# A change to a kernel

A Trainium2 kernel in raw Bass. Each change is traced through the code before it is run; then its result is given, and at the end why.

## The inputs

From the reference program:

~~~python
kernel_name = 'mk_adj_preln_d4_adj_r2_58a23c'
~~~

The reference program's inputs, by name, type and shape:

~~~text
x: float32 [8, 2048, 64]
adj: int32 [2048, 2048]
L0_gnn_W: float32 [64, 64]
L0_gnn_a: float32 [128, 1]
L0_gnn_gamma: float32 [2048]
L0_gnn_beta: float32 [2048]
L1_gnn_Wh: float32 [4, 64, 64]
L1_gnn_bh: float32 [4, 64]
L1_gnn_Wo: float32 [64, 256]
L1_gnn_bo: float32 [64]
L1_gnn_gamma: float32 [64]
L1_gnn_beta: float32 [64]
L2_gnn_weight: float32 [64, 64]
L2_gnn_query: float32 [64, 64]
L2_gnn_key_p: float32 [64, 64]
L3_gnn_W: float32 [64, 64]
L3_gnn_a: float32 [128, 1]
~~~

## The kernel

This version passes the check below. Parts that the changes do not touch are left out, as marked.

~~~python
import concourse.bass as bass
from concourse import mybir
from contextlib import ExitStack
F32 = mybir.dt.float32
F16 = mybir.dt.float16
I32 = mybir.dt.int32
ALU = mybir.AluOpType
ACT = mybir.ActivationFunctionType
AX = mybir.AxisListType
P = 128
B, N, D = 8, 2048, 64
NT = N // P
E = B * D
# ... lines 14 to 16 left out
DK = float(N) ** 0.5
NL = 16
RW = D + 2
# ... lines 20 to 22 left out
SLOTS = [BY_RANK[PLACE_OF.index(t)] for t in range(NT)]
NU = 5
UNITS = [dict(heads=1, w=RW, slope=0.2, factor=1.0 / DK, add=True),
# ... lines 26 to 28 left out
         dict(heads=1, w=RW, slope=0.2, factor=1.0, add=True)]
NRB = 4
LATE = 3
ROWBUF = [max(SLOTS[i::NRB]) * RW * B for i in range(NRB)]
# ... lines 33 to 35 left out
NSC = 3
NHR = 4
NPS = 4
JOB_AT = [0, NT, NT * (HEADS + 1), NT * (HEADS + 2), NT * (HEADS + 3)]
def job(u, t, h=0):
    return JOB_AT[u] + UNITS[u]["heads"] * t + h
def chunks(t):
    K = SLOTS[t]
    n = -(-K // CHUNK)
    return [(K * c // n, K * (c + 1) // n - K * c // n) for c in range(n)]
def act_part(u, n):
    return max(1, n // 4) if UNITS[u]["add"] else n // 3 if u in (1, 2) else n // 2
# ... lines 48 to 50 left out
def count_chunks():
    act = 0
    for u, un in enumerate(UNITS):
        for t in range(NT):
            if un["add"]:
                act += 1
            else:
                for h in range(un["heads"]):
                    for c, (_, n) in enumerate(chunks(t)):
                        CHUNK_OF[u, t, h, c] = len(CHUNK_OF)
                        act += act_part(u, n) > 0
# ... lines 62 to 77 left out
FAR_UNITS = ([dict(layer=0, keys=0, values=0, own=0, w=RW, slope=0.2, factor=1.0 / DK, add=True)]
             + [dict(layer=1, keys=h, values=h, own=h, w=D, slope=None, factor=1.0, add=False)
                for h in range(HEADS)]
             + [dict(layer=1, keys=H2, values=H2, own=None, w=D, slope=None, factor=1.0, add=False)]
             + [dict(layer=2, keys=0, values=1, own=2, w=D, slope=0.01, factor=1.0, add=False)]
             + [dict(layer=3, keys=0, values=0, own=0, w=RW, slope=0.2, factor=1.0, add=True)])
PROJ = [(1, RW), (HEADS, D), (3, D), (1, RW)]
# ... lines 85 to 89 left out
    return 16 * len(range(slot, 4 * NT * (layer + 1), NST))
def far_steps(u):
# ... lines 92 to 104 stand in the diff
    tabs = [nc.dram_tensor(f"tab{l}", (PROJ[l][0] * N, B * PROJ[l][1]), F32, kind="Internal").ap() for l in range(4)]
    h1_rows = nc.dram_tensor("h1_rows", (N, E), F32, kind="Internal").ap()
# ... lines 107 to 109 left out
    tables = [tabs[0], h1_rows, h2_table, h3_rows, tabs[3]]
    owns = [None] + [nc.dram_tensor(f"own{u}", (N, E if u < 4 else B * RW), F32, kind="Internal").ap()
                     for u in range(1, NU)]
    ctx = ExitStack()
    with ctx:
        def sb(name, shape, dt=F32):
            return ctx.enter_context(nc.sbuf_tensor(name, shape, dt))
        def sem(name):
            return ctx.enter_context(nc.semaphore(name))
# ... lines 119 to 122 left out
            def take(width):
                at[0] += width
                assert at[0] <= big_w, at[0]
                return big[:, at[0] - width:at[0]]
            return take
        X = big[:, 0:NT * E].rearrange("p (t e) -> p t e", t=NT)
        take = taker(NT * E)
# ... lines 130 to 141 left out
        nstage = take(NPS * 4 * RW).rearrange("p (s e) -> p s e", s=NPS)
# ... lines 143 to 152 left out
        take = taker(NT * E)
        adjt = take(3 * N).bitcast(I32).rearrange("p (s n) -> p s n", s=3)
        masks = [take(N // 2).bitcast(F16) for _ in range(4)]\
            + [beyond[:, i * N // 2:(i + 1) * N // 2].bitcast(F16) for i in range(2)]
# ... lines 157 to 163 stand in the diff
        classes, classi = take(NV), take(NV).bitcast(I32)
        wload = take(16 * D)
        lists = take(NT * NL).rearrange("p (t k) -> p t k", t=NT)
        ones = take(P)
# ... lines 168 to 176 left out
        take = taker(NT * E)
        far_H = take(NT * E).rearrange("p (t e) -> p t e", t=NT)
        far_out = take(NT * E).rearrange("p (t e) -> p t e", t=NT)
        far_rows = [take(NT * RW) for _ in range(3)]
# ... lines 181 to 190 left out
        WB = [sb("WB0", [P, 1, 2, RW]), sb("WB1", [P, HEADS, 2, D]), sb("WB2", [P, 3, 2, D]),
              sb("WB3", [P, 1, 2, RW])]
# ... lines 193 to 217 left out
        def bank(i, n=1):
            return PS[:, i * 512:(i + n) * 512]
# ... lines 220 to 224 left out
        BACK_BANK = 3
# ... lines 226 to 233 left out
        w_in = sem("w_in")
        iota_made = sem("iota_made")
# ... lines 236 to 242 stand in the diff
        rank_summed = sem("rank_summed")
        rank_taken = sem("rank_taken")
# ... lines 245 to 277 left out
        half_stored = [sem(f"half_stored{i}") for i in range(NPS)]
        pair_scattered = [sem(f"pair_scattered{i}") for i in range(2)]
        half_projected = sem("half_projected")
        half_staged = sem("half_staged")
# ... lines 282 to 357 left out
        def over_d(ap, n):
            return ap.unsqueeze(2).to_broadcast([P, n, D])
        def feature(r):
            return rows64[:, r, :].unsqueeze(1).to_broadcast([P, B, D])
        def width(u):
            return UNITS[u]["w"] * B
        def rows_of(u, t):
            return rowbuf[t % NRB][:, 0:SLOTS[t] * width(u)].rearrange("p (k e) -> p k e", e=width(u))
        def scores(u, t):
            nh, K = UNITS[u]["heads"], SLOTS[t]
            return sc[:, t % NSC, 0:nh * K * B].rearrange("p (h k b) -> p h k b", h=nh, k=K)
# ... lines 369 to 373 left out
        def rows_free(engine, g):
            if g >= NRB:
                u, t = divmod(g - NRB, NT)
                if UNITS[u]["add"]:
# ... lines 378 to 381 left out
        def rows_written(pool, u):
            if u == 0:
                for i in range(NPS):
                    pool.wait_ge(half_stored[i], 16 * (2 * NT // NPS))
# ... lines 386 to 391 left out
        def own_written(sp, u):
            if u == 4:
                for i in range(NPS):
                    sp.wait_ge(half_stored[i], 16 * (2 * NT // NPS) * 2)
# ... lines 396 to 407 left out
        def table_far(u, tab):
            if tab == H2:
                return h2_table
            return tabs[FAR_UNITS[u]["layer"]][tab * N:(tab + 1) * N, :]
# ... lines 412 to 414 left out
        def load_far(sp, u):
# ... lines 416 to 418 left out
            with sp.Fori(0, B) as b:
                sp.wait_ge(far_summed, NT * (B * u + b) + 1)
                for to, tab in zip(far_rows, (un["keys"], un["values"], queries)):
                    rows = table_far(u, tab).rearrange("(t p) (b c) -> p t b c", p=P, b=B)
                    sp.dma_start(to[:, 0:NT * w].rearrange("p (t c) -> p t c", t=NT).unsqueeze(2),
# ... lines 424 to 428 left out
        def load_weights(engine, i):
# ... lines 430 to 435 left out
                             L1_Wo.rearrange("o (h d) -> o h d", h=HEADS)).then_inc(w_in, 16)
            engine.dma_start(wload[D:P, (8 + i) * D:(9 + i) * D], L3_W).then_inc(w_in, 16)
# ... lines 438 to 443 stand in the diff
                sp.dma_start(abc[:, 0, :], L0_a.rearrange("a o -> (a o)").partition_broadcast(P)).then_inc(w_in, 16)
                sp.dma_start(abc[:, 1, :], L3_a.rearrange("a o -> (a o)").partition_broadcast(P)).then_inc(w_in, 16)
                for i, v in enumerate([L1_bo, L1_gamma, L1_beta]):
                    sp.dma_start(rows64[:, i, :], v.partition_broadcast(P)).then_inc(w_in, 16)
            for c in range(NT):
# ... lines 449 to 470 stand in the diff
            sp.dma_start(SI[:, :, :], by_place[:, :, 2 * E:]).then_inc(info_loaded, 16)
            def near():
                def load_self(u, t):
                    if 0 <= t < NT:
                        rows_free(sp, NT * u + t)
                        sp.dma_start(rowbuf[t % NRB][:, 0:width(u)], owns[u][t * P:(t + 1) * P, :])\
                          .then_inc(self_loaded[t % NRB], 16)
                def store_h(l, t):
                    if 0 <= t < NT:
                        k = NT * (0, 0, 2)[l] + t
                        sp.wait_ge(h_made, NT * (l - 1) + t + 1)
                        sp.dma_start(owns[2 * l - 1][t * P:(t + 1) * P, :], hring[:, k % NHR, :])\
                          .then_inc(hrow_stored[k % NHR], 16)
                def store_h2(t):
                    if 0 <= t < NT:
                        sp.wait_ge(h2_out, t + 1)
                        sp.dma_start(owns[2][t * P:(t + 1) * P, :], hring[:, (NT + t) % NHR, :])\
                          .then_inc(hrow_stored[(NT + t) % NHR], 16)
                def load_rows(i):
                    for j, to in enumerate((X, H0)):
                        sp.dma_start(to[:, 4 * i:4 * i + 4, :], by_place[:, 4 * i:4 * i + 4, j * E:(j + 1) * E])\
# ... lines 492 to 497 left out
                for u in range(NU):
# ... lines 499 to 508 left out
                    else:
                        for m in range(NT + 10):
# ... lines 511 to 516 left out
                            if u == 3:
                                store_halves(3, m - 6)
# ... lines 519 to 522 left out
            def far_away():
                def store(layer, t):
                    ng, w = PROJ[layer]
                    for q in range(4):
                        m = 4 * (NT * layer + t) + q
                        to = tabs[layer][0:ng * N, :].rearrange("(g t p) e -> t p g e", g=ng, p=P)
                        sp.wait_ge(staged, m + 1)
                        sp.dma_start(to[t, :, :, 2 * q * w:2 * (q + 1) * w],
# ... lines 531 to 533 left out
                for i in range(NPS):
                    sp.wait_ge(half_stored[i], 16 * (2 * NT // NPS))
                for t in range(NT):
                    sp.dma_start(X[:, t, :].rearrange("p (b d) -> p b d", b=B),
# ... lines 538 to 553 left out
                for b in range(B):
                    sp.dma_start(out[b, :, :].rearrange("(t p) d -> p t d", p=P),
                                 X[:, 0:NT, b * D:(b + 1) * D]).then_inc(out_stored, 16)
# ... lines 557 to 564 left out
        def _(pool):
            pool.memset(ident[:, :], 0.0).then_inc(ident_made, 1)
            pool.memset(ones[:, :], 1.0).then_inc(ident_made, 1)
# ... lines 568 to 571 left out
            pool.iota(classi, pattern=[[-1, NV]], base=NV - 1, channel_multiplier=0).then_inc(iota_made, 1)
# ... lines 573 to 576 left out
            pool.memset(averaging[D:P, D:P], 1.0 / D).then_inc(consts_made, 1)
            pool.wait_ge(ident_made, 3)
            pool.wait_ge(consts_made, 3)
# ... lines 580 to 589 stand in the diff
                                   pattern=[[1, P if q == 4 else E]], channel_multiplier=-1).then_inc(triangle_made, 1)
            for c in range(NT):
# ... lines 592 to 595 left out
                pool.tensor_tensor(own_bits[:, c, :], mine, ident[:, :], ALU.mult).then_inc(own_found, 1)
# ... lines 597 to 605 left out
            def near():
# ... lines 607 to 621 left out
                def centre(l, t):
                    if 0 <= t < NT:
# ... lines 624 to 626 left out
                        pool.tensor_tensor(bd(norm_rows(l, t)), bd(X[:, t, :]), over_d(stats[:, 1, v], B), ALU.subtract)\
                            .then_inc(centred, 1)
                def weigh(u, t, h):
                    if 0 <= t < NT:
                        g, S, rows = NT * u + t, scores(u, t), rows_of(u, t)
# ... lines 632 to 634 left out
                        for c, (k, n) in enumerate(chunks(t)):
# ... lines 636 to 638 left out
                            n -= act_part(u, n)
                            for j in range(n):
                                ins = pool.tensor_tensor(bd(wbuf[:, i % NWB, j, :]), bd(rows[:, k + j, :]),
                                                         over_d(S[:, h, k + j, :], B), ALU.mult)
                            ins.then_inc(pool_weighed, 1)
                def finish2(m):
                    t = m - 5
                    if 0 <= t < NT:
                        pool.wait_ge(o_scaled, t + 1)
                        pool.tensor_tensor(bd(no[:, t % 4, :]), bd(no[:, t % 4, :]), feature(1), ALU.mult)\
                            .then_inc(o_affine, 1)
                def put_rows(u, t):
                    if 0 <= t < NT:
                        if u == 4:
                            at = 2 * t % NPS
                            pool.wait_ge(half_staged, 2 * (NT + t) + 2)
                            rows, to = nstage[:, at:at + 2, :].rearrange("p i e -> p (i e)"), pair_scattered[t % 2]
                        else:
                            pool.wait_ge(*((h_made, t + 1), (h2_out, t + 1), (h_made, NT + t + 1))[u - 1])
                            rows, to = hring[:, t % NHR, :], hrow_scattered[t % NHR]
                        pool.indirect_dma_start(out=tables[u], out_offset=bass.IndirectOffsetOnAxis(ap=node[:, t, :], axis=0),
                                                in_=rows, in_offset=None).then_inc(to, 16)
                def put_back(t):
                    if 0 <= t < NT:
                        pool.wait_ge(x_final, t + 1)
                        pool.indirect_dma_start(out=finished, out_offset=bass.IndirectOffsetOnAxis(ap=node[:, t, :], axis=0),
                                                in_=X[:, t, :], in_offset=None).then_inc(put_in_order, 16)
                def add_beta(t):
                    pool.wait_ge(x_added, t + 1)
                    pool.tensor_tensor(bd(X[:, t, :]), bd(X[:, t, :]), feature(2), ALU.add).then_inc(beta_added, 1)
# ... lines 669 to 704 left out
            def far_away():
                def centre(layer, t):
                    if layer < 3 and 0 <= t < NT:
                        n, v = NT * layer + t, slice(B * t, B * (t + 1))
                        pool.wait_ge(mean_made, n + 1)
                        pool.tensor_tensor(bd(far_H[:, t, :]), bd(X[:, t, :]), over_d(stats[:, 1, v], B), ALU.subtract)\
                            .then_inc(centred, 1)
                def finish(u, i):
# ... lines 713 to 724 left out
                    if u == HEADS + 1 and 3 <= i <= NT + 2:
# ... lines 726 to 728 left out
                        pool.tensor_tensor(bd(o), bd(o), over_d(ln[:, 1, (t % 2) * B:(t % 2 + 1) * B], B), ALU.mult)\
                            .then_inc(z_affine, 1)
                        pool.wait_ge(z_affine, 3 * t + 1)
                        pool.tensor_tensor(bd(o), bd(o), feature(1), ALU.mult).then_inc(z_affine, 1)
# ... lines 733 to 735 left out
                        pool.tensor_tensor(X[:, t, :], o, X[:, t, :], ALU.add).then_inc(x1_made, 1)
# ... lines 737 to 756 left out
        def _(act):
# ... lines 758 to 791 left out
            def take_turned(to):
# ... lines 793 to 795 left out
                act.activation(to, turn_bank(k), ACT.Copy).then_inc(turn_freed, 1)
            def halves(l, t, parts):
                if 0 <= t < NT:
                    for q in parts:
                        m = 2 * (NT * (l // 3) + t) + q
                        act.wait_ge(half_projected, m + 1)
                        if m >= NPS:
                            act.wait_ge(half_stored[m % NPS], 16 * (m // NPS))
# ... lines 804 to 806 left out
                        act.activation(nstage[:, m % NPS, :], b[:, 0:4 * RW], ACT.Copy).then_inc(half_staged, 1)
            def rows_step(s):
                halves(0, s - 5, (0, 1))
                t = s - 5
                if 0 <= t < NT:
                    act.wait_ge(h0_back, t + 1)
                    act.activation(XH[t][:, E:2 * E], bank(BACK_BANK), ACT.Copy).then_inc(xh_made, 1)
                if s == RANK_STEP + 1:
                    act.wait_ge(tiles_counted, 1)
                    act.activation(counts, bank(BACK_BANK), ACT.Copy).then_inc(counts_made, 1)
# ... lines 817 to 827 left out
                if 0 <= t < NT:
                    act.wait_ge(xvar_made, t + 1)
                    if t >= 4:
                        act.wait_ge(h0_made, t - 3)
                    act.activation(rT[:, t % 4, :], bank(7), ACT.Ln, bias=epsc[:, 0:1]).then_inc(xvar_logged, 1)
                    act.wait_ge(xvar_logged, t + 1)
# ... lines 834 to 840 stand in the diff
                    rows_step(s)
            for s in range(sum(len(v) for v in STEPS_WITH.values()), NT + 6):
                rows_step(s)
            def near():
# ... lines 845 to 865 left out
                def exp(u, t):
                    if 0 <= t < NT:
                        act.wait_ge(scored, NT * u + t + 1)
                        S = sc[:, t % NSC, 0:UNITS[u]["heads"] * SLOTS[t] * B]
                        act.activation(S, S, ACT.Exp).then_inc(exped, 1)
                def weigh(u, t, h):
                    if 0 <= t < NT:
                        g, S, rows = NT * u + t, scores(u, t), rows_of(u, t)
# ... lines 874 to 876 left out
                        for c, (k, n) in enumerate([(0, SLOTS[t])] if UNITS[u]["add"] else chunks(t)):
                            a = act_part(u, n)
                            if not UNITS[u]["add"] and a and CHUNK_OF[u, t, h, c] >= NWB:
                                act.wait_ge(chunk_summed, CHUNK_OF[u, t, h, c] - NWB + 1)
                            for j in range(n - a, n):
                                for b in range(B):
                                    row = rows[:, k + j, :].rearrange("p (b c) -> p b c", b=B)[:, b, 0:D]
                                    to = row if UNITS[u]["add"] else \
                                        wbuf[:, CHUNK_OF[u, t, h, c] % NWB, j, b * D:(b + 1) * D]
                                    ins = act.activation(to, row, ACT.Copy, scale=S[:, h, k + j, b:b + 1])
# ... lines 887 to 1089 left out
        def _(pe):
# ... lines 1091 to 1106 left out
                pe.matmul(pps[1 + h % 2][:, h * D:(h + 1) * D], wload[lo:lo + D, (4 + 2 * hh) * D:(6 + 2 * hh) * D],
                          wload[lo:lo + D, (4 + 2 * hh) * D:(5 + 2 * hh) * D], start=True, stop=True)
# ... lines 1109 to 1115 stand in the diff
                                   start=True, stop=True)
                mm.then_inc(tiles_counted, 1)
                pe.wait_ge(counts_made, 1)
                pe.matmul(bank(BACK_BANK), before, onehot, start=True, stop=False)
                for q in range(4):
                    mm = pe.matmul(bank(BACK_BANK), counts[:, q * P:(q + 1) * P], later[:, q, :], start=False, stop=(q == 3))
# ... lines 1122 to 1125 left out
            def turn(to, rows):
                for q in range(4):
                    mm = pe.transpose(to[:, q * P:(q + 1) * P], rows[:, q * P:(q + 1) * P], ident[:, :])
# ... lines 1129 to 1135 left out
            def half(l, t, q, hT_):
                m = 2 * (NT * (l // 3) + t) + q
                b = bank(4 + q) if l == 0 else bank(7 - 6 * q)
                if t >= 1:
                    pe.wait_ge(half_staged, m - 1)
                for i in range(2):
                    mm = pe.matmul(b[:, i * 2 * RW:(i + 1) * 2 * RW], hT_[:, (2 * q + i) * P:(2 * q + i + 1) * P],
# ... lines 1143 to 1147 left out
            for s in range(NT + 5):
# ... lines 1149 to 1164 left out
                if 0 <= t < NT:
# ... lines 1166 to 1172 left out
                    if s == RANK_STEP + 1:
                        pe.wait_ge(rank_taken, 1)
                    turn(bank(BACK_BANK), h0T[:, t % 4, :]).then_inc(h0_back, 1)
                if s == RANK_STEP:
# ... lines 1177 to 1180 left out
            pe.matmul(bank(7)[:, 0:1], ones, small[:, 15, 0:1], start=True, stop=True).then_inc(bad_summed, 1)
            def near():
                def add_up(u, t, h=0):
                    if u == 1:
                        to = bank(2 * (job(1, t, h) % 2))
                    elif UNITS[u]["add"]:
                        to = bank(t % 4)
                    else:
                        to = bank(t % 2 if u == 2 else 0)
                    if UNITS[u]["add"]:
# ... lines 1191 to 1193 left out
                        K = SLOTS[t]
                        for k in range(K):
                            mm = pe.matmul(to.rearrange("p (b d) -> p b d", b=B), ident[:, :],
                                           rows[:, k, :].rearrange("p (b c) -> p b c", b=B)[:, :, 0:D],
                                           start=(k == 0), stop=(k == K - 1))
                        mm.then_inc(summed, 1)
                    else:
                        parts = chunks(t)
                        if u == 2:
                            pe.matmul(to.rearrange("p (b d) -> p b d", b=B), ident[:, :], feature(0), start=True, stop=False)
                        for c, (_, n) in enumerate(parts):
                            i, a = CHUNK_OF[u, t, h, c], act_part(u, n)
# ... lines 1206 to 1208 left out
                            for k in range(n):
                                first, last = c == 0 and k == 0, c == len(parts) - 1 and k == n - 1
                                if u == 2:
                                    mm = pe.matmul(to, ident[:, :], wbuf[:, i % NWB, k, :], start=False, stop=last)
                                else:
                                    for q in range(4):
                                        mm = pe.matmul(to[:, q * P:(q + 1) * P], wbuf[:, i % NWB, k, q * P:(q + 1) * P],
# ... lines 1216 to 1240 left out
                pe.wait_ge(half_staged, 2 * NT)
# ... lines 1242 to 1322 left out
            def far_away():
# ... lines 1324 to 1362 left out
                def attend_far(u):
                    un = FAR_UNITS[u]
                    w, kw = un["w"], 2 if un["add"] else D
                    keys, values, queries = (r[:, 0:NT * w].rearrange("p (t c) -> p t c", t=NT) for r in far_rows)
# ... lines 1367 to 1370 left out
                    with pe.Fori(0, B) as b:
# ... lines 1372 to 1378 left out
                        with pe.Fori(0, NT) as t:
# ... lines 1380 to 1391 left out
                            for c in range(NT):
                                mm = pe.matmul(tps[0][:, 0:D], far_pT[:, c * P:(c + 1) * P], values[:, c, 0:D],
# ... lines 1394 to 1411 left out
        def _(dve):
            done = [order_done, 0]
            def run(ins):
                done[1] += 1
                ins.then_inc(done[0], 1)
                dve.wait_ge(done[0], done[1])
            def tell(ins, to, value):
                ins.then_inc(to, 1)
                dve.wait_ge(to, value)
            deg, clamped, rank, place1, place = (small[:, i, :] for i in (0, 2, 3, 4, 1))
# ... lines 1422 to 1424 left out
            run(dve.memset(epsc[:, :], EPS))
            for s in (far_summed, far_bias_made, far_scored):
# ... lines 1427 to 1433 stand in the diff
                dve.wait_ge(w_copied, 2)
                for i in range(2):
                    lo, hi = i * D, (i + 1) * D
                    for l, wb in enumerate((WB[0], WB[3])):
                        for to, half in ((D, 1), (D + 1, 0)):
                            run(dve.tensor_tensor(wtmp[lo:hi, :], wb[lo:hi, 0, i, 0:D],
                                                  abc[lo:hi, l, half * D:(half + 1) * D], ALU.mult))
                            ins = dve.tensor_reduce(wb[lo:hi, 0, i, to:to + 1], wtmp[lo:hi, :], AX.X, ALU.add)
# ... lines 1442 to 1445 left out
            def tell_classes():
                dve.wait_ge(mask_made, NT)
                run(dve.tensor_scalar(clamped, deg, float(NV - 1), None, ALU.min))
                hot = onehot.rearrange("p (v t) -> p v t", v=NV)
                tell(dve.tensor_tensor(hot, clamped.unsqueeze(1).to_broadcast([P, NV, NT]),
# ... lines 1451 to 1459 stand in the diff
                    if further:
                        run(dve.tensor_scalar(tmp, rank, float(P * r), float(P * further), ALU.is_ge, ALU.mult))
                        run(dve.tensor_tensor(place, place, tmp, ALU.add))
                tell(dve.tensor_copy(placei[:, :], place), place_made, 1)
            def find_caps():
                run(dve.memset(cap, float(BY_RANK[-1])))
                for t in range(NT - 1):
                    if BY_RANK[t] > BY_RANK[t + 1]:
                        run(dve.tensor_scalar(tmp, rank, float(P * (t + 1)), float(BY_RANK[t] - BY_RANK[t + 1]),
                                              ALU.is_lt, ALU.mult))
                        run(dve.tensor_tensor(cap, cap, tmp, ALU.add))
            def end_row(t):
# ... lines 1472 to 1474 left out
                tell(dve.scalar_tensor_tensor(h0T[:, t % 4, :], bank(C_BANK[t % 3]), 0.0, rT[:, t % 4, :], ALU.max, ALU.mult),
                     h0_made, t + 1)
            for c in range(NT):
                dve.wait_ge(own_cleared, c + 1)
                tell(dve.tensor_tensor(ranked, masks[c % len(masks)], codes, ALU.mult), mask_used, c + 1)
                for q in range(4):
                    run(dve.max(cand[:, 0, q * 8:(q + 1) * 8], ranked[:, q * (N // 4):(q + 1) * (N // 4)]))
                run(dve.max(lists[:, c, 0:8], cand[:, 0, :]))
                run(dve.match_replace(cand[:, 1, :], lists[:, c, 0:8], cand[:, 0, :], 0.0))
# ... lines 1484 to 1494 stand in the diff
                        run(dve.memset(xi[:, :, 2 + NL:3 + NL], 0.0))
                if c == RANKED_AFTER:
                    tell_classes()
                for part, (lo, hi) in enumerate(INFO_PARTS):
                    if c == hi - 1:
                        xi = XI[0] if part == 0 else XI[1][:, lo - 7:hi - 7, :]
                        run(dve.tensor_scalar(valid[:, lo:hi, :], lists[:, lo:hi, :], 0.0, None, ALU.is_gt))
                        run(dve.tensor_scalar(lists[:, lo:hi, :], lists[:, lo:hi, :], -1.0, 0.0, ALU.add, ALU.max))
# ... lines 1503 to 1512 stand in the diff
            run(dve.tensor_reduce(nvalid, valid[:, :, :], AX.X, ALU.add))
            run(dve.tensor_tensor(bad, deg, cap, ALU.is_gt))
# ... lines 1515 to 1518 left out
            tell(dve.tensor_reduce(allbad, bad, AX.X, ALU.add), bad_made, 1)
# ... lines 1520 to 1522 left out
            def near():
                done[:] = [after_order, 0]
                dve.wait_ge(info_loaded, 16)
                def row_mean(l, s):
                    if 0 <= s < NT:
                        n, v = NT * (l - 1) + s, slice(B * s, B * (s + 1))
                        run(dve.tensor_reduce(stats[:, 0, v], bd(X[:, s, :]), AX.X, ALU.add))
                        tell(dve.tensor_scalar(stats[:, 1, v], stats[:, 0, v], 1.0 / D, None, ALU.mult), mean_made, n + 1)
                def variance(l, s):
                    if 0 <= s < NT:
                        n, v = NT * (l - 1) + s, slice(B * s, B * (s + 1))
                        dve.wait_ge(squared, n + 1)
                        tell(dve.tensor_reduce(stats[:, 2, v], bd(sqn[:, n % 2, :]), AX.X, ALU.add), var_made, n + 1)
                def end_norm(l, s):
                    if 0 <= s < NT:
                        n, v, h = NT * (l - 1) + s, slice(B * s, B * (s + 1)), norm_rows(l, s)
                        dve.wait_ge(sd_made, n + 1)
                        tell(dve.scalar_tensor_tensor(bd(h), bd(h), 0.0, over_d(stats[:, 3, v], B), ALU.max, ALU.mult),
                             h_made, n + 1)
                def lower(u, t):
                    if 0 <= t < NT:
                        nh, K, S = UNITS[u]["heads"], SLOTS[t], scores(u, t)
                        S2 = S
                        if UNITS[u]["slope"] is not None:
                            S2 = sc2[:, 0:K * B].rearrange("p (h k b) -> p h k b", h=1, k=K)
                            run(dve.scalar_tensor_tensor(S2[:, 0, :, :], S[:, 0, :, :], UNITS[u]["slope"], S[:, 0, :, :],
                                                         ALU.mult, ALU.max))
                        mb = gbias[:, t, 0:K].unsqueeze(1).unsqueeze(3).to_broadcast([P, nh, K, B])
                        top = mx[:, 0, 0:nh * B].rearrange("p (h b) -> p h b", h=nh)
                        if UNITS[u]["factor"] == 1.0:
                            run(dve.tensor_tensor(S, S2, mb, ALU.add))
                        else:
                            run(dve.scalar_tensor_tensor(S[:, 0, :, :], S2[:, 0, :, :], UNITS[u]["factor"], mb[:, 0, :, :],
                                                         ALU.mult, ALU.add))
# ... lines 1557 to 1562 stand in the diff
                        total = mx[:, 1, 0:nh * B].rearrange("p (h b) -> p h b", h=nh)
# ... lines 1564 to 1569 stand in the diff
                    g = NT * u + t
                    if t >= NSC:
                        dve.wait_ge(pool_weighed, CHUNKS_BY[g - NSC])
# ... lines 1573 to 1575 left out
                def add_terms(u, t):
                    if 0 <= t < NT:
                        K = SLOTS[t]
                        rows_here(u, t)
                        rows = rows_of(u, t).rearrange("p k (b c) -> p k b c", b=B)
                        run(dve.tensor_tensor(scores(u, t)[:, 0, :, :], rows[:, :, :, D],
                                              rows[:, 0, :, D + 1].unsqueeze(1).to_broadcast([P, K, B]), ALU.add))
                        lower(u, t)
                def weigh(u, t):
# ... lines 1585 to 1591 stand in the diff
                    pr = prod[:, 0:n * E].rearrange("p (k e) -> p k e", k=n)
                    if u == 1:
                        return dve.tensor_tensor(pr.rearrange("p k (q c) -> p k q c", q=4),
                                                 rows.rearrange("p k (q c) -> p k q c", q=4),
                                                 q_half(h // 2, h).unsqueeze(1).to_broadcast([P, n, 4, 2 * D]), ALU.mult)
                    mine = bank(4 + t % (4 if u == 2 else 2))
                    return dve.tensor_tensor(pr, rows, mine.unsqueeze(1).to_broadcast([P, n, E]), ALU.mult)
                def reduce(u, t, h, k, n):
                    run(dve.tensor_reduce(scores(u, t)[:, h, k:k + n, :].rearrange("p k b -> p (k b)"),
                                          bd(prod[:, 0:n * E]), AX.X, ALU.add))
# ... lines 1602 to 1607 left out
                def bn_scale(t):
                    if 0 <= t < NT:
# ... lines 1610 to 1613 left out
                        run(dve.tensor_tensor(b[:, 10:11], b[:, 9:10], gamma[:, t, :], ALU.mult))
                        run(dve.tensor_tensor(b[:, 12:13], b[:, 6:7], b[:, 10:11], ALU.mult))
# ... lines 1616 to 1623 left out
                def elu_add(t):
                    if 0 <= t < NT:
                        o = no[:, t % 4, :]
                        run(dve.scalar_tensor_tensor(X[:, t, :], o, 0.0, X[:, t, :], ALU.max, ALU.add))
                        dve.wait_ge(elu_exped, t + 1)
                        tell(dve.scalar_tensor_tensor(X[:, t, :], na[:, t % 2, :], -1.0, X[:, t, :], ALU.add, ALU.add),
                             x_added, t + 1)
                def finish2(m):
                    t = m - 5
                    if 0 <= t < NT:
                        dve.wait_ge(o_affine, t + 1)
                        dve.wait_ge(beta_added, t + 1)
                        tell(dve.tensor_tensor(X[:, t, :], no[:, t % 4, :], X[:, t, :], ALU.add), x1_added, t + 1)
# ... lines 1637 to 1641 left out
                    if 0 <= t < NT:
                        o, mean = no[:, t % 4, :], ln[:, 0, (t % 2) * B:(t % 2 + 1) * B]
                        dve.wait_ge(o_relu, t + 1)
                        tell(dve.scalar_tensor_tensor(o, bank(t % 2), 0.2, o, ALU.mult, ALU.add), sum_used, t + 1)
                        run(dve.tensor_reduce(mean, bd(o), AX.X, ALU.add))
                        tell(dve.tensor_scalar(mean, mean, -1.0 / D, None, ALU.mult), z_mean, t + 1)
# ... lines 1648 to 1681 left out
                for u in (2, 3):
                    for m in range(NT + 10):
                        divide(u, m - 1)
                        t = m - 4
                        if u == 2 and 0 <= t < NT:
# ... lines 1687 to 1690 left out
                            tell(dve.tensor_tensor(nshift[:, v], ln[:, 0, v], ln[:, 1, v], ALU.mult), z_shift, t + 1)
                            if t >= NT - LATE:
                                o = no[:, t % 4, :]
                                run(dve.tensor_tensor(bd(o), bd(o), over_d(ln[:, 1, v], B), ALU.mult))
# ... lines 1695 to 1709 left out
                        else:
# ... lines 1711 to 1713 left out
                            if 0 <= t < NT:
                                dve.wait_ge(z_made, NT * HEADS + t + 1)
                                tell(dve.tensor_tensor(X[:, t, :], bank(6), X[:, t, :], ALU.add), sum_used, NT + t + 1)
                            row_mean(3, t)
                for m in range(NT + 3):
# ... lines 1719 to 1723 left out
                    if 0 <= t < NT:
                        dve.wait_ge(summed, NT + t + 1)
                        tell(dve.scalar_tensor_tensor(X[:, t, :], bank(t % 4), 0.0, X[:, t, :], ALU.max, ALU.add),
                             x_final, t + 1)
            def far_away():
# ... lines 1729 to 1811 left out
                def attend_far(u):
# ... lines 1813 to 1818 left out
                    with dve.Fori(0, B) as b:
                        m = B * u + b
                        at = [0]
                        def chain(ins, before):
                            at[0] += 1
                            ins.then_inc(done, 1)
                            dve.wait_ge(done, before + at[0])
                        before = b * (ops_b + NT * ops_t)
# ... lines 1827 to 1842 left out
                        with dve.Fori(0, NT) as t:
                            n = NT * m + t
                            at[0] = 0
                            before = b * (ops_b + NT * ops_t) + ops_b + t * ops_t
                            dve.wait_ge(far_adj_loaded, 16 * (n + 1))
                            dve.tensor_scalar(far_bias, far_adj, 0.0, NEG, ALU.is_le, ALU.mult).then_inc(far_bias_made, 1)
# ... lines 1849 to 1859 left out
                            dve.tensor_scalar(far_sum[:, 2:3], far_sum[:, 1:2], -1.0, None, ALU.mult).then_inc(far_masked, 1)
# ... lines 1861 to 1868 left out
                            to = far_out[:, bass.ds(t, 1), bass.ds(b * D, D)].rearrange("p o d -> p (o d)")
# ... lines 1870 to 1923 left out
~~~

## The check

Each version is built for the chip and then run in the instruction-level simulator with its race detector on. The run must end, and the outputs must be finite and agree with the reference within bounds. A version can fail by a data race, a semaphore race, a deadlock, NaN or inf, wrong values, a read of memory that it has not written, or a refusal by the build. The simulator fills memory that was never written with NaN and refuses most reads of bytes that still belong to an earlier tile.

## Change 1, to the kernel above

~~~diff
--- before.py
+++ after.py
@@ -92,13 +92,14 @@
     return NT + (LAG[u] + PREP - 1 if u in LAG else 5)
 NV = 32
 INFO_PARTS = [(0, 7), (7, 12), (12, NT)]
-RANKED_AFTER = 11
-RANK_STEP = 9
-ROWS_ENDED = {5: [0], 6: [1], 8: [2], 9: [3], 10: [4], 11: [5, 6], 12: [7, 8], 13: [9, 10], 14: [11, 12],
-              15: [13, 14, 15]}
-STEPS_WITH = {3: [0], 4: [1], 6: [2], 7: [3], 9: [4], 10: [5], 12: [6], 13: [7], 15: [8]}
-X_WITH = {0: [0], 1: [1], 3: [2], 4: [3], 6: [4], 7: [5], 9: [6], 10: [7], 12: [8], 13: [9],
-          15: [10, 11, 12, 13, 14, 15]}
+RANKED_AFTER = 13
+RANK_STEP = 11
+ROWS_ENDED = {4: [0], 5: [1], 6: [2], 7: [3], 8: [4], 9: [5], 10: [6], 11: [7], 12: [8], 13: [9], 14: [10, 11],
+              15: [12, 13, 14, 15]}
+STEPS_WITH = {3: [0], 4: [1], 5: [2], 6: [3], 7: [4], 8: [5], 9: [6], 10: [7], 11: [8], 12: [9], 13: [10], 15: [11]}
+X_WITH = {0: [0], 1: [1], 2: [2], 3: [3], 5: [4], 6: [5], 7: [6], 8: [7], 9: [8], 10: [9], 11: [10], 12: [11],
+          13: [12, 13], 15: [14, 15]}
+STORED_WITH = {10: 0, 11: 1, 12: 2, 13: 3, 14: 4, 15: 5}
 def program(nc, x, adj, L0_W, L0_a, L0_gamma, L0_beta, L1_Wh, L1_bh, L1_Wo, L1_bo, L1_gamma, L1_beta,
             L2_weight, L2_query, L2_key, L3_W, L3_a, out):
     xs = nc.dram_tensor("xs", (N, 2 * E + NI), F32, kind="Internal").ap()
@@ -157,7 +158,7 @@
         ranked = take(N // 2).bitcast(F16)
         codes = take(N // 2).bitcast(F16)
         later = take(4 * E // 2).bitcast(F16).rearrange("p (q s) -> p q s", q=4)
-        triangle = take(2 * E).rearrange("p (i s) -> p i s", i=2)
+        standing = take(E)
         before, ones16 = (take(P // 2).bitcast(F16) for _ in range(2))
         onehot = take(E // 2).bitcast(F16)
         counts = take(E // 2).bitcast(F16)
@@ -236,7 +237,6 @@
         ident_made = sem("ident_made")
         consts_made = sem("consts_made")
         triangle_made = sem("triangle_made")
-        triangle_cast = sem("triangle_cast")
         onehot_made = sem("onehot_made")
         tiles_counted = sem("tiles_counted")
         counts_made = sem("counts_made")
@@ -438,6 +438,14 @@
             engine.dma_start(turned_w[0:HEADS, 2, i * D:(i + 1) * D], L1_bh).then_inc(w_in, 16)
         @block.sync
         def _(sp):
+            def store_halves(l, t):
+                if 0 <= t < NT:
+                    for q in range(2):
+                        m = 2 * (NT * (l // 3) + t) + q
+                        to = tabs[0] if l == 0 else owns[4]
+                        sp.wait_ge(half_staged, m + 1)
+                        sp.dma_start(to[t * P:(t + 1) * P, q * 4 * RW:(q + 1) * 4 * RW], nstage[:, m % NPS, :])\
+                          .then_inc(half_stored[m % NPS], 16)
             def load_vectors():
                 sp.dma_start(turned_w[0:NT, 0, :], L0_gamma.rearrange("(t p) -> t p", p=P)).then_inc(w_in, 16)
                 sp.dma_start(turned_w[0:NT, 1, :], L0_beta.rearrange("(t p) -> t p", p=P)).then_inc(w_in, 16)
@@ -449,22 +457,15 @@
                 if c >= 3:
                     sp.wait_ge(mask_made, c - 2)
                 sp.dma_start(adjt[:, c % 3, :], ADJ[:, c, :]).then_inc(adj_loaded[c % 3], 16)
-                if c == 2:
+                if c == 1:
                     load_weights(sp, 1)
-                if c == 3:
                     load_vectors()
                 for t in X_WITH.get(c, []):
                     sp.dma_start(XH[t][:, 0:E].rearrange("p (b d) -> p b d", b=B),
                                  x[:, t * P:(t + 1) * P, :].rearrange("b n d -> n b d")).then_inc(x_in[t // 2], 16)
-            def store_halves(l, t):
-                if 0 <= t < NT:
-                    for q in range(2):
-                        m = 2 * (NT * (l // 3) + t) + q
-                        to = tabs[0] if l == 0 else owns[4]
-                        sp.wait_ge(half_staged, m + 1)
-                        sp.dma_start(to[t * P:(t + 1) * P, q * 4 * RW:(q + 1) * 4 * RW], nstage[:, m % NPS, :])\
-                          .then_inc(half_stored[m % NPS], 16)
-            for t in range(NT):
+                if c in STORED_WITH:
+                    store_halves(0, STORED_WITH[c])
+            for t in range(max(STORED_WITH.values()) + 1, NT):
                 store_halves(0, t)
             by_place = xs.rearrange("(t p) e -> p t e", p=P)
             sp.wait_ge(scattered, 16 * NT)
@@ -580,10 +581,9 @@
             pool.tensor_tensor(centring[:, :], ident[:, :], averaging[:, :], ALU.subtract).then_inc(consts_made, 1)
             for w in (*WB, WoB, MB):
                 pool.memset(w[:, :, :, :], 0.0).then_inc(consts_made, 1)
+            pool.memset(ones16, 1.0).then_inc(triangle_made, 1)
             def make_triangle(q):
-                t = triangle[:, q % 2, 0:P if q == 4 else E]
-                if q >= 2:
-                    pool.wait_ge(triangle_cast, q)
+                t = before if q == 4 else later[:, q, :]
                 pool.memset(t, 1.0).then_inc(consts_made, 1)
                 pool.wait_ge(consts_made, 10 + q + 1)
                 pool.affine_select(out=t, in_=t, compare_op=ALU.is_gt, fill=0.0, base=0 if q == 4 else -P * q,
@@ -834,7 +834,7 @@
                     act.activation(rT[:, t % 4, :], rT[:, t % 4, :], ACT.Exp, scale=-0.5).then_inc(xvar_rooted, 1)
             for c in range(NT):
                 make_mask(c)
-                if c == 1:
+                if c == 2:
                     double_weights()
                     double_products()
                 for s in STEPS_WITH.get(c, []):
@@ -1109,7 +1109,7 @@
             pe.matmul(pps[1][:, HEADS * D:(HEADS + 1) * D], wqk[0:D, 1, :], wqk[0:D, 0, 0:D],
                       start=True, stop=True).then_inc(w_multiplied, 1)
             def find_ranks():
-                pe.wait_ge(triangle_cast, 6)
+                pe.wait_ge(triangle_made, 6)
                 pe.wait_ge(onehot_made, 1)
                 for q in range(4):
                     mm = pe.matmul(bank(BACK_BANK)[:, q * P:(q + 1) * P], onehot[:, q * P:(q + 1) * P], ones16,
@@ -1427,7 +1427,6 @@
                 tell(dve.memset(far_sum[:, :], 0.0), s, 1)
             dve.wait_ge(ident_made, 3)
             dve.wait_ge(iota_made, 3)
-            tell(dve.tensor_copy(ones16, ones), triangle_cast, 1)
             run(dve.tensor_copy(codes, codei))
             run(dve.tensor_copy(classes, classi))
             def make_terms():
@@ -1451,9 +1450,8 @@
                                        classes.unsqueeze(2).to_broadcast([P, NV, NT]), ALU.is_equal), onehot_made, 1)
             def find_places():
                 dve.wait_ge(rank_summed, 1)
-                earlier = triangle[:, 0, :]
-                tell(dve.tensor_tensor(earlier, bank(BACK_BANK), onehot, ALU.mult), rank_taken, 1)
-                run(dve.tensor_reduce(rank, earlier.rearrange("p (v t) -> p t v", v=NV), AX.X, ALU.add))
+                tell(dve.tensor_tensor(standing, bank(BACK_BANK), onehot, ALU.mult), rank_taken, 1)
+                run(dve.tensor_reduce(rank, standing.rearrange("p (v t) -> p t v", v=NV), AX.X, ALU.add))
                 run(dve.tensor_scalar(place, rank, float(P * PLACE_OF[0]), None, ALU.add))
                 for r in range(1, NT):
                     further = PLACE_OF[r] - PLACE_OF[r - 1] - 1
@@ -1484,11 +1482,6 @@
                 run(dve.max(lists[:, c, 8:16], cand[:, 1, :]))
                 if c == 3:
                     make_terms()
-                if 2 <= c < 7:
-                    q = c - 2
-                    dve.wait_ge(triangle_made, q + 1)
-                    tell(dve.tensor_copy(before if q == 4 else later[:, q, :], triangle[:, q % 2, 0:P if q == 4 else E]),
-                         triangle_cast, q + 2)
                 if c == 7:
                     for xi, (lo, hi) in zip(XI, ((0, 7), (7, NT))):
                         run(dve.tensor_copy(xi[:, :, NI - 1].bitcast(I32), iot[:, lo:hi]))
@@ -1503,10 +1496,10 @@
                         run(dve.tensor_copy(xi[:, :, 2:2 + NL].bitcast(I32), lists[:, lo:hi, :]))
                         tell(dve.tensor_scalar(xi[:, :, 3 + NL:2 + 2 * NL], valid[:, lo:hi, 0:NL - 1], -NEG, NEG,
                                                ALU.mult, ALU.add), lists_made, part + 1)
+                if c == RANKED_AFTER + 1:
+                    find_places()
                 for t in ROWS_ENDED.get(c, []):
                     end_row(t)
-                if c == RANKED_AFTER:
-                    find_places()
             find_caps()
             dve.wait_ge(own_cleared, NT)
             run(dve.tensor_reduce(diag, own_bits, AX.X, ALU.add))
@@ -1557,6 +1550,8 @@
                         run(dve.tensor_reduce(top, S.rearrange("p h k b -> p h b k"), AX.X, ALU.max))
                         tell(dve.tensor_tensor(S, S, top.unsqueeze(2).to_broadcast([P, nh, K, B]), ALU.subtract),
                              scored, NT * u + t + 1)
+                def kept_in_bank(n):
+                    return bank(7)[:, 0:n * B].rearrange("p (k b) -> p k b", k=n)
                 def divide(u, t):
                     if 0 <= t < NT:
                         nh, K, S = UNITS[u]["heads"], SLOTS[t], scores(u, t)
@@ -1564,6 +1559,10 @@
                         dve.wait_ge(exped, NT * u + t + 1)
                         run(dve.tensor_reduce(total, S.rearrange("p h k b -> p h b k"), AX.X, ALU.add))
                         run(dve.reciprocal(total, total))
+                        if UNITS[u]["add"]:
+                            n = K - act_part(u, K)
+                            run(dve.tensor_tensor(kept_in_bank(n), S[:, 0, 0:n, :], total.to_broadcast([P, n, B]), ALU.mult))
+                            K, S = K - n, S[:, :, n:K, :]
                         tell(dve.tensor_tensor(S, S, total.unsqueeze(2).to_broadcast([P, nh, K, B]), ALU.mult),
                              normed, NT * u + t + 1)
                 def rows_here(u, t):
@@ -1585,7 +1584,7 @@
                     if 0 <= t < NT:
                         n = SLOTS[t] - act_part(u, SLOTS[t])
                         v = rows_of(u, t)[:, 0:n, :].rearrange("p k (b c) -> p k b c", b=B)[:, :, :, 0:D]
-                        tell(dve.tensor_tensor(v, v, scores(u, t)[:, 0, 0:n, :].unsqueeze(3).to_broadcast([P, n, B, D]),
+                        tell(dve.tensor_tensor(v, v, kept_in_bank(n).unsqueeze(3).to_broadcast([P, n, B, D]),
                                                ALU.mult), dve_weighed, NT * (u // 4) + t + 1)
                 def multiply(u, t, h, k, n):
                     rows = rows_of(u, t)[:, k:k + n, :]
~~~

### Trace

**Step 1. Hunks in order.**
- Tables: `RANKED_AFTER` 13, `RANK_STEP` 11, and new `ROWS_ENDED`, `STEPS_WITH`, `X_WITH`, `STORED_WITH`.
- `triangle` (2E words) becomes `standing` (E words). `triangle_cast` is removed.
- SP: `store_halves` is defined earlier. Weights and vectors load at c == 1. Stores of tiles 0 to 5 enter the loop.
- Pool: memset of `ones16`, and triangles built in place in `later`/`before` (fp16).
- ACT: weight doubling moves from c == 1 to c == 2.
- PE: `find_ranks` waits `triangle_made` 6.
- DVE: casts are removed, `find_places` moves to c == 14 ahead of the row ends, and `standing` takes the rank product.
- DVE near: `kept_in_bank` (bank 7) holds the scores that `divide` scales for DVE, and `weigh` reads them.

**Step 2. Tables.** `STEPS_WITH` lists steps 0 to 11, 12 in all, and the tail loop starts at 12. `ROWS_ENDED` covers 0 to 15 once each: ten singles, then 10, 11, then 12 to 15. `X_WITH` covers 0 to 15. `STORED_WITH` covers 0 to 5, and the tail starts at 6. Nothing is missed or done twice.

**Step 3. Triangle semaphores.** The `ones16` memset gives 1 and five `affine_select` calls give 5, so `pe.wait_ge(triangle_made, 6)` is the full count and every increment comes from Pool. `consts_made` before the triangles is 3 + 1 + 6 (four WB, WoB, MB) = 10, so `10 + q + 1` still names the q-th memset and orders the select behind it. The removed `triangle_cast` waits protected the two-slot ring. Each q now has its own bytes, so no reuse remains. `later[:, q, :]` is [128, 512] and `before` is [128, 128], matching the patterns. The printed readers in `find_ranks` come after the wait.

**Step 4. `standing`.** It is fp32 [128, 512], written by DVE from one PSUM input and one SBUF input, then reduced by DVE after `tell`. Space shrinks by E words. This closes.

**Step 5. Can SP's early stores block the adjacency loads?** At c = 10 SP issues adjacency 10 and then waits `half_staged` 1 and 2, which ACT makes in step 5 at its c = 8. Adjacency 8 was issued before. At c = 12 the store of tile 2 needs step 7 (ACT c = 10). At c = 15 the store of tile 5 needs step 10 (ACT c = 13), after adjacency 15 is issued. In the other direction, step 7 writes m = 4, 5 and needs `half_stored` 16, tile 0, at SP c = 10, which itself waits only `mask_made` 8. Step 9 needs tile 2 stored at SP c = 12 (`mask_made` 10), and ACT is then at c = 12. Step 11 needs tile 4 at SP c = 14 (`mask_made` 12), and ACT is at 15. Step 12 needs tile 5 at SP c = 15. No cycle.

**Step 6. Do x tiles arrive in time?** For tiles 4 to 11, tile t is issued at c = t + 1, while step s runs at ACT c = s + 3 through step 10. Tiles 12 and 13 come at 13 and the last two at 15. SP's `mask_made` wait at c is for c - 2, already met; from c = 11 the x loads also stand behind the stores' `half_staged` waits, traced in step 5. This closes for the printed lines.

**Step 7. The rank exchange.** DVE at c = 13 runs `tell_classes`, waiting `mask_made` 16. ACT must pass step 10, which needs `h0_made` for tile 5 (ended at DVE c = 9). Six masks exist, so mask 15 needs roughly use 10, already made. Then `onehot_made` rises and PE's `find_ranks` at step 11 counts. ACT step 12 first runs `halves(0, 7)` and `h0_back` 8, then copies counts. Tile 7 ended at DVE c = 11, and PE must have turned it by step 11. The old numbers asked the same of tile 5 at step 9, which fixes PE's back tile at s - 4 or nearer, so tile 7 is turned at step 11.

**Step 8. Can `end_row(9)` at c = 13 precede `find_places` safely?** PE at step 12 stops at `pe.wait_ge(rank_taken, 1)` until DVE reaches c = 14, so tile 9's variance must come before that wait. Formerly tile 6 stood before a stop in step 10, a distance of 4. Now it is 3. The stop lies inside the row-back branch of step 12, after lines 1149 to 1164. Variance for tile 9 must be done by the early part of step 12. Back-turning tile s - 4 needs `h0_made` of s - 4 in that step, so a variance offset of 3 or less is natural. The exact line is left out. ACT's step 12 reaches its Ln after the counts copy, which does not wait on `rank_taken`. No cycle is shown.

**Step 9. Row ends 10 to 15.** They follow `find_places`, so PE has been released, and ACT's tail steps start after all masks. The rT ring waits `h0_made` t - 3, earlier tiles in DVE order.

**Step 10. Weight loads.** ACT doubling at c = 2 follows the SP load at c = 1, and DVE needs `w_copied` at c = 3, before ACT step 0 need matter. The wait values on `w_in` are left out. The total of increments is unchanged.

**Step 11. `divide` arithmetic.** For `K, S = K - n, S[:, :, n:K, :]` the right side is evaluated first with the old K, so S covers n to K and the new K is `act_part`. `total` is [P, 1, B] in add units, and broadcasting to [P, n, B] is legal. ACT reads only rows `n - a` to n of S, exactly the scaled part. DVE reads the other part from the bank. Products are unchanged.

**Step 12. Operand rules.** The bank write is fp32. `weigh` has one SBUF and one PSUM input. The Trainium skill's page on PSUM allows VectorE one tensor input from PSUM. n × 8 floats fits 512 for the short slot lists. The write is followed by `run`, so the read is ordered.

**Step 13. Single buffering.** S had three slots, while bank 7 has one. `divide(t+1)` before `weigh(t)` would give wrong values. The loop lines for units 0 and 4 that hold these calls are left out, so this stays the main open risk.

**Step 14. Other users of bank 7.** Add units sum in `bank(t % 4)`, 0 to 3. Layer 3's `half` uses banks 7 and 1 in unit 3. Unit 4's `add_terms` needs gathered rows, which need the scattered table, which needs `half_staged`, after ACT's read. Before unit 0 come the ACT Ln reads, ended through `h0_made`, and the `bad_summed` column, whose reader is left out but which decides the path before it is taken. Unit 2's `mine` may be bank 7, between the add units. PE's preparation for unit 1 during unit 0's tail is not printed.

**Step 15. Weighing.** No printed line gives a fault. The riskiest new access is `kept_in_bank(n)` in bank 7, a single buffer, closed within a tile by `run` and DVE order. Next is the rank exchange, closed by `onehot_made` rising at c = 13 and `find_places` standing ahead of the row ends at c = 14. The forecast is a pass. If it fails, a conflict or stale value in bank 7 is likeliest.

Verdict before the run: it passes the check (chance of passing: 75 in 100).

### Result

The version passed the check. It also gave the right result on a Trainium2 chip.

## Why change 1 passed

A near version deadlocked:

~~~text
DeadlockException: Deadlock detected!
simulate(): machine quiescent with 40 timeline(s) still parked — deadlock:
  core 0 I-108: parked on SemWait { wait: SyncWait { sync_type: semaphore, id: 103, ant_name: Some("mask_made"), wait_mode: sem_ge_imm, wait_value: Some(12), wait_reg: None }, receive_overhead_ns: 0 }
  core 0 I-11445: parked on SemWait { wait: SyncWait { sync_type: semaphore, id: 174, ant_name: Some("half_staged"), wait_mode: sem_ge_imm, wait_value: Some(5), wait_reg: None }, receive_overhead_ns: 29 }
[cut]
~~~

From that version to this one (the hunks that bear on the fault; one other is left out):

~~~diff
--- before.py
+++ after.py
@@ -100,4 +100,5 @@
 X_WITH = {0: [0], 1: [1], 2: [2], 3: [3], 5: [4], 6: [5], 7: [6], 8: [7], 9: [8], 10: [9], 11: [10], 12: [11],
           13: [12, 13], 15: [14, 15]}
+STORED_WITH = {10: 0, 11: 1, 12: 2, 13: 3, 14: 4, 15: 5}
 def program(nc, x, adj, L0_W, L0_a, L0_gamma, L0_beta, L1_Wh, L1_bh, L1_Wo, L1_bo, L1_gamma, L1_beta,
             L2_weight, L2_query, L2_key, L3_W, L3_a, out):
@@ -438,4 +439,12 @@
         @block.sync
         def _(sp):
+            def store_halves(l, t):
+                if 0 <= t < NT:
+                    for q in range(2):
+                        m = 2 * (NT * (l // 3) + t) + q
+                        to = tabs[0] if l == 0 else owns[4]
+                        sp.wait_ge(half_staged, m + 1)
+                        sp.dma_start(to[t * P:(t + 1) * P, q * 4 * RW:(q + 1) * 4 * RW], nstage[:, m % NPS, :])\
+                          .then_inc(half_stored[m % NPS], 16)
             def load_vectors():
                 sp.dma_start(turned_w[0:NT, 0, :], L0_gamma.rearrange("(t p) -> t p", p=P)).then_inc(w_in, 16)
@@ -455,13 +464,7 @@
                     sp.dma_start(XH[t][:, 0:E].rearrange("p (b d) -> p b d", b=B),
                                  x[:, t * P:(t + 1) * P, :].rearrange("b n d -> n b d")).then_inc(x_in[t // 2], 16)
-            def store_halves(l, t):
-                if 0 <= t < NT:
-                    for q in range(2):
-                        m = 2 * (NT * (l // 3) + t) + q
-                        to = tabs[0] if l == 0 else owns[4]
-                        sp.wait_ge(half_staged, m + 1)
-                        sp.dma_start(to[t * P:(t + 1) * P, q * 4 * RW:(q + 1) * 4 * RW], nstage[:, m % NPS, :])\
-                          .then_inc(half_stored[m % NPS], 16)
-            for t in range(NT):
+                if c in STORED_WITH:
+                    store_halves(0, STORED_WITH[c])
+            for t in range(max(STORED_WITH.values()) + 1, NT):
                 store_halves(0, t)
             by_place = xs.rearrange("(t p) e -> p t e", p=P)
~~~

The tightest place is the staging ring of `NPS` = 4 slots. Tiles 0 and 1 fill it, so in step 7 ACT's `halves(0, 2)` (m = 4) waits `half_stored[0]` for 16. `STEPS_WITH` runs that step at c = 10, after 11 masks.

In the near version SP stored nothing until its adjacency loop ended. That loop waits `mask_made, c - 2`, which is 12 at c = 14. ACT had made only 11 masks and waited for a store that stood behind that wait, which closes the cycle. I-108 on `mask_made` 12 fits SP. I-11445 on `half_staged` 5 is likely PE's `pe.wait_ge(half_staged, m - 1)` with m = 6.

Here `STORED_WITH` has SP store tile 0 at c = 10, behind `mask_made` 8 and `half_staged` 1 and 2 (ACT c = 8). Tiles 1 to 5 follow at c = 11 to 15, in time for steps 8 to 12.

The original kernel stored after the loop too. It was safe because step 7 came at c = 13: 14 masks were made by then, and SP's last wait asks for 13.

The deciding rule comes from the code: a queue issues in order, so a store behind a wait cannot free the slot which that wait depends on.

The trace in hindsight. Step 5 decided it: it ran both directions and found the release of m = 4 at SP c = 10. One phrase in it is false: "which itself waits only `mask_made` 8". SP at c = 10 also waits `half_staged` 1 and 2. The step had named these itself, and ACT makes them at c = 8, so its conclusion stands.

Steps 7, 8, 10, 13 and 14 rested on left-out lines; step 8 called its variance offset "natural", a guess. The simulator pass and the right result on the chip settle these doubts for this version, including order and reuse in bank 7. Step 15 ranked bank 7 as the riskiest access, while the near version's failure lay in the store ring.

To carry over. When producer steps move earlier in a loop, recount for each ring slot which queue frees it, and check that the freeing instruction does not stand behind a wait on the same producer's later progress.
